# A change to a kernel

A Trainium2 kernel in raw Bass. Each change is traced through the code before it is run; then its result is given, and at the end why.

## The inputs

From the reference program:

~~~python
kernel_name = 'mk_xattn_ffn_d2_seqx_r8_a6c5c4'
~~~

The reference program's inputs, by name, type and shape:

~~~text
x: float32 [4, 256, 256]
ctx_2048: float32 [4, 256, 256]
itok_BxS_0_1023: int32 [4, 256]
mask_BxSxS2_ff0: float32 [4, 256, 256]
L0_xattn_wq: float32 [256, 256]
L0_xattn_bq: float32 [256]
L0_xattn_wk: float32 [256, 256]
L0_xattn_bk: float32 [256]
L0_xattn_wv: float32 [256, 256]
L0_xattn_bv: float32 [256]
L0_xattn_wo: float32 [256, 256]
L0_xattn_bo: float32 [256]
L0_ffn_Wg: float32 [8, 256, 256]
L0_ffn_Wu: float32 [8, 256, 256]
L0_ffn_Wd: float32 [8, 256, 256]
L0_ffn_Wr: float32 [256, 8]
L0_ffn_temperature: float32 [1]
L1_xattn_W_kvc: float32 [256, 64]
L1_xattn_W_dq: float32 [256, 96]
L1_xattn_W_uq: float32 [96, 2048]
L1_xattn_W_qr: float32 [96, 1024]
L1_xattn_W_uk: float32 [64, 2048]
L1_xattn_W_kr: float32 [64, 64]
L1_xattn_W_uv: float32 [64, 2048]
L1_xattn_W_o: float32 [2048, 256]
L1_ffn_ln1_w: float32 [256]
L1_ffn_ln2_w: float32 [256]
L1_ffn_Wq: float32 [256, 4096]
L1_ffn_Wk: float32 [256, 512]
L1_ffn_Wv: float32 [256, 512]
L1_ffn_Wo: float32 [4096, 256]
L1_ffn_Wr: float32 [256, 32]
L1_ffn_expert_bias: float32 [32]
L1_ffn_Wg: float32 [32, 256, 128]
L1_ffn_Wu: float32 [32, 256, 128]
L1_ffn_Wd: float32 [32, 128, 256]
L1_ffn_Wsg: float32 [256, 128]
L1_ffn_Wsu: float32 [256, 128]
L1_ffn_Wsd: float32 [128, 256]
~~~

## The kernel

This version passes the check below. Parts that the changes do not touch are left out, as marked.

~~~python
import math
from contextlib import ExitStack
import concourse.bass as bass
from concourse import mybir
F32 = mybir.dt.float32
F32R = mybir.dt.float32r
BF16 = mybir.dt.bfloat16
I32 = mybir.dt.int32
ALU = mybir.AluOpType
ACT = mybir.ActivationFunctionType
AX_X = mybir.AxisListType.X
P = 128
B, S, D = 4, 256, 256
TOK = B * S
NT = TOK // P
KD = D // P
MAGIC = 1.5 * 2.0 ** 23
NEG = -1e30
class Env:
    def __init__(self, nc, ctx, dram):
        self.nc, self.ctx, self.dram = nc, ctx, dram
        self.stage_ctx, self.stage_sems = ctx, []
    def sb(self, name, shape, dt=F32, ctx=None):
        return (ctx or self.ctx).enter_context(self.nc.sbuf_tensor(name, shape, dt))
    def sem(self, name):
        handle = self.stage_ctx.enter_context(self.nc.semaphore(name))
        self.stage_sems.append(handle)
        return handle
    def stage(self, build):
        with ExitStack() as self.stage_ctx:
# ... lines 31 to 33 left out
            runs, first = [], numbers[0]
            for a, b in zip(numbers, numbers[1:] + [None]):
                if b != a + 1:
                    runs.append(range(first, a + 1))
                    first = b
            with self.nc.Block() as block:
                @block.sync
                def _(sp):
                    for run in runs:
                        sp.sem_clear(run)
def tokens(t):
    return slice(t * P, (t + 1) * P)
def wait_from_one(eng, sem, value):
    if not isinstance(value, int) or value > 0:
        eng.wait_ge(sem, value)
def split3(pe, out, a, b, start, stop):
    (ah, al), (bh, bl) = a, b
# ... lines 51 to 56 stand in the diff
        sb = lambda n, s, d=F32: env.sb(f"{tag}_{n}", s, d, mem)
        self.stats = sb("bn_stats", [P, NT, 6])
        self.moments = sb("moments", [P, NT, 2])
        self.square = sb("square", [P, D]) if rms_weight is not None else None
        self.var_eps = sb("var_eps", [P, NT])
        self.rstd = sb("rstd", [P, NT])
        self.xn = sb("xn", [P, NT, D]) if dst is None else dst
        s = lambda n: env.sem(f"{tag}_{n}")
        self.s_stats, self.s_moments, self.s_var = s("stats_done"), s("moments_done"), s("var_done")
        self.s_rstd, self.s_xn = s("rstd_done"), s("xn_ready")
        self.s_tr, self.s_hi, self.s_lo = s("xT_in_psum"), s("xT_hi_ready"), s("xT_lo_ready")
    def scalar_stats(self, act):
        for t in range(NT):
            if t:
                act.wait_ge(self.s_stats, t)
            act.activation(self.square[:], self.e.x[:, t, :], ACT.Square,
                           accum_out=self.moments[:, t, 0:1]).then_inc(self.s_stats, 1)
    def vector_normalise(self, dve, kept=None):
        x = self.e.x
        if self.rms is None:
# ... lines 77 to 82 left out
            dve.tensor_scalar(self.var_eps[:], self.moments[:, :, 1], 1e-5, None, ALU.add).then_inc(self.s_var, 1)
        else:
            dve.wait_ge(self.s_stats, NT)
            dve.tensor_scalar(self.var_eps[:], self.moments[:, :, 0], 1.0 / D, 1e-5,
                              ALU.mult, ALU.add).then_inc(self.s_var, 1)
# ... lines 88 to 90 left out
        for t in range(NT):
            if self.rms is None:
                dve.tensor_scalar(self.xn[:, t, :], x[:, t, :], self.moments[:, t, 0:1], self.rstd[:, t:t + 1],
                                  ALU.subtract, ALU.mult).then_inc(self.s_xn, 1)
# ... lines 95 to 100 left out
    def tensor_transpose(self, pe, banks):
        for b in range(B):
# ... lines 103 to 106 left out
            for k in range(KD):
                for t in range(2):
                    last = pe.transpose(bank[:, k, t, :], self.xn[:, 2 * b + t, k * P:(k + 1) * P], self.e.ident[:])
            last.then_inc(self.s_tr, 1)
    def scalar_hi(self, act, banks, hi):
        for b in range(B):
            act.wait_ge(self.s_tr, b + 1)
            act.activation(hi[:, :, b * S:(b + 1) * S], banks[b % 2][:].rearrange("p (k q) -> p k q", k=KD),
                           ACT.Copy).then_inc(self.s_hi, 1)
    def vector_lo(self, dve, banks, hi, lo):
        for b in range(B):
            dve.wait_ge(self.s_hi, b + 1)
            cols = slice(b * S, (b + 1) * S)
            dve.tensor_tensor(lo[:, :, cols], banks[b % 2][:].rearrange("p (k q) -> p k q", k=KD),
                              hi[:, :, cols].bitcast(F32), ALU.subtract).then_inc(self.s_lo, 1)
# ... lines 122 to 125 left out
class Quant:
    def __init__(self, env, tag, mem, n):
        self.n = n
        self.scale, self.inv = env.sb(f"{tag}_scale", [P, n], F32, mem), env.sb(f"{tag}_inv", [P, n], F32, mem)
        self.work = env.sb(f"{tag}_work", [P, n, D], F32, mem)
        self.whole = env.sb(f"{tag}_whole", [P, n, D], BF16, mem)
        self.stepped, self.ready = env.sem(f"{tag}_stepped"), env.sem(f"{tag}_ready")
    def run(self, dve, rows):
        n = self.n
        dve.tensor_reduce(self.scale[:], rows, AX_X, ALU.max, apply_absolute_value=True).then_inc(self.stepped, 1)
        dve.wait_ge(self.stepped, 1)
        dve.tensor_scalar(self.scale[:], self.scale[:], 1.0 / QMAX, QEPS, ALU.mult, ALU.max).then_inc(self.stepped, 1)
        dve.wait_ge(self.stepped, 2)
        dve.reciprocal(self.inv[:], self.scale[:]).then_inc(self.stepped, 1)
# ... lines 140 to 147 left out
def quantised_attention(env):
    nc, dram, x = env.nc, env.dram, env.x
    bank = env.bank
    with ExitStack() as mem:
        sb = lambda n, s, d=F32: env.sb(f"qa_{n}", s, d, mem)
        sem = lambda n: env.sem(f"qa_{n}")
# ... lines 154 to 167 left out
        with ExitStack() as prep:
            sp_ = lambda n, s, d=F32: env.sb(f"qa_{n}", s, d, prep)
            norm = Norm(env, "qa", prep)
# ... lines 171 to 177 left out
            s_hi, s_lo, s_ones = sem("hi_ready"), sem("lo_ready"), sem("ones_ready")
            s_diag, s_rows, s_rowc = sem("diag_ready"), sem("w_rows_in_psum"), sem("w_rows_copied")
            s_wTp, s_wT, s_xTp, s_xT = sem("wT_in_psum"), sem("wT_ready"), sem("xqT_in_psum"), sem("xqT_ready")
            s_kv, s_kvc, s_q, s_qs, s_qb = (sem(n) for n in (
# ... lines 182 to 262 left out
        with ExitStack() as loop:
# ... lines 264 to 268 left out
            prob = sl("prob", [P, 4, 2, S])
            nmax, rsum, rinv = sl("nmax", [P, 4, 2]), sl("rsum", [P, 4, 2]), sl("rinv", [P, 4, 2])
            pT = sl("pT", [P, 2, HG0, S])
# ... lines 272 to 274 left out
            s_T, s_Ta, s_Tv = sem("qk_T_in_psum"), sem("q_and_low_keys_copied"), sem("high_keys_copied")
            s_s, s_sm, s_max, s_exp, s_inv = (sem(n) for n in (
                "scores_in_psum", "scores_masked", "max_ready", "exp_ready", "row_inverse_ready"))
            s_pT, s_pTa, s_pTv = sem("pT_in_psum"), sem("pT_copied_by_scalar"), sem("pT_copied_by_vector")
            s_o, s_oc, s_oT, s_done = sem("oT_in_psum"), sem("oT_copied"), sem("o_in_psum"), sem("o_ready")
# ... lines 280 to 302 left out
            def _(act):
                act.wait_ge(s_mask, 16)
                act.wait_ge(s_zero, 2)
                with act.Fori(0, B) as b:
                    with act.Fori(0, NG0) as g:
# ... lines 308 to 316 left out
                        for u in range(4):
                            act.wait_ge(s_max, 4 * it + u + 1)
                            for j in range(2):
                                act.activation(prob[:, u, j, :], prob[:, u, j, :], ACT.Exp, bias=nmax[:, u, j:j + 1],
                                               accum_out=rsum[:, u, j:j + 1]).then_inc(s_exp, 1)
# ... lines 322 to 407 left out
        with ExitStack() as fin:
# ... lines 409 to 411 left out
            s_oTp, s_oT2, s_y, s_ys, s_add = (sem(n) for n in (
# ... lines 413 to 447 left out
I = 128
CH = 512
NC = TOK // CH
RW = 33
def experts(env, tag, layer):
# ... lines 453 to 457 left out
    WCOLS = 2 * KD * I + D
    with ExitStack() as mem:
        sb = lambda n, s, d=F32: env.sb(f"{tag}_{n}", s, d, mem)
        sem = lambda n: env.sem(f"{tag}_{n}")
        rms_w = sb("rms_w", [P, D]) if layer else None
        norm = Norm(env, tag, mem, rms_w)
        h_hi, h_lo = sb("h_hi", [P, KD, TOK], F32R), sb("h_lo", [P, KD, TOK], F32R)
# ... lines 465 to 475 left out
        w_hi = [sb(f"w_hi{j}", [P, WCOLS], F32R) for j in range(2)]
        w_lo = [sb(f"w_lo{j}", [P, WCOLS], F32R) for j in range(2)]
# ... lines 478 to 490 left out
        s_const, s_wr, s_stage = sem("const_loaded"), sem("wr_split"), [sem(f"stage_loaded{j}") for j in range(2)]
# ... lines 492 to 495 left out
        s_hi, s_lo = sem("unit_hi_ready"), sem("unit_lo_ready")
# ... lines 497 to 500 left out
        s_add, s_twice = sem("residual_added"), sem("input_added_again")
        Y = env.bank[0:4]
# ... lines 503 to 655 left out
            def step(ins):
                steps[0] += 1
                ins.then_inc(s_wpart, 1)
                dve.wait_ge(s_wpart, steps[0])
# ... lines 660 to 776 left out
HG = 4
NG = H1 // HG
FW = KVC + RD
def latent_attention(env):
    nc, dram, x = env.nc, env.dram, env.x
    with ExitStack() as mem:
        sb = lambda n, s, d=F32: env.sb(f"la_{n}", s, d, mem)
        sem = lambda n: env.sem(f"la_{n}")
        bank = env.bank
# ... lines 786 to 791 left out
        bias = sb("bias", [P, NT, S], BF16)
# ... lines 793 to 797 left out
        s_val, s_qcp, s_qch, s_qcl = (sem(n) for n in ("vals_ready", "q_cT_in_psum", "q_cT_hi_ready", "q_cT_lo_ready"))
# ... lines 799 to 803 left out
        s_q, s_qc, s_rot, s_roped = sem("q_in_psum"), sem("q_copied"), sem("q_rotated"), sem("q_roped")
        s_qT, s_qTh, s_qTl = sem("qT_in_psum"), sem("qT_hi_ready"), sem("qT_lo_ready")
        s_s, s_max, s_exp, s_inv, s_prob = (sem(n) for n in (
            "scores_in_psum", "max_ready", "exp_ready", "row_inverse_ready", "prob_ready"))
        s_pT, s_pTh, s_pTl = sem("pT_in_psum"), sem("pT_hi_ready"), sem("pT_lo_ready")
        s_o, s_oh, s_ol = sem("oT_in_psum"), sem("oT_hi_ready"), sem("oT_lo_ready")
        s_y, s_add = sem("y_in_psum"), sem("residual_added")
        half = RD // 2
        SCALE = 1.0 / math.sqrt(HD1 + RD)
        with ExitStack() as prep:
            sb = lambda n, s, d=F32: env.sb(f"la_{n}", s, d, prep)
            norm = Norm(env, "la", prep)
# ... lines 816 to 824 left out
            h_hi, h_lo = sb("h_hi", [P, KD, TOK], F32R), sb("h_lo", [P, KD, TOK], F32R)
# ... lines 826 to 879 left out
            def _(dve):
# ... lines 881 to 901 left out
                for t in range(2):
                    cs = lambda v, lo, n: v[:, t, lo:lo + n].unsqueeze(1).broadcast_to([P, B, n])
# ... lines 904 to 924 left out
                for n in range(2):
                    dve.wait_ge(s_kTh, n + 1)
                    cols = slice(n * 512, (n + 1) * 512)
                    dve.tensor_tensor(kT_lo[:, cols], bank[4 + n][:], kT_hi[:, cols].bitcast(F32),
                                      ALU.subtract).then_inc(s_kTl, 1)
                for c in range(2):
                    dve.wait_ge(s_qch, c + 1)
                    cols = slice(c * 512, (c + 1) * 512)
# ... lines 933 to 937 left out
            def _(pe):
# ... lines 939 to 974 left out
                for c in range(2):
                    pe.wait_ge(norm.s_lo, 2 * c + 2)
                    cols = slice(c * 512, (c + 1) * 512)
# ... lines 978 to 986 left out
        sb = lambda n, s, d=F32: env.sb(f"la_{n}", s, d, mem)
# ... lines 988 to 990 left out
        rot_a, rot_b = sb("rot_a", [P, 2, HG, RD]), sb("rot_b", [P, 2, HG, RD])
        qT_hi, qT_lo = sb("qT_hi", [P, 2, HG, P], F32R), sb("qT_lo", [P, 2, HG, P], F32R)
        prob = sb("prob", [P, 4, 2, S])
        nmax, rsum, rinv = sb("nmax", [P, 4, 2]), sb("rsum", [P, 4, 2]), sb("rinv", [P, 4, 2])
        pT_hi, pT_lo = sb("pT_hi", [P, 2, HG, S], F32R), sb("pT_lo", [P, 2, HG, S], F32R)
        oT_hi, oT_lo = sb("oT_hi", [P, HG, S], F32R), sb("oT_lo", [P, HG, S], F32R)
# ... lines 997 to 1021 left out
        def _(act):
            with act.Fori(0, B * NG) as it:
# ... lines 1024 to 1030 left out
                for u in range(4):
                    act.wait_ge(s_max, 4 * it + u + 1)
                    for j in range(2):
                        act.activation(prob[:, u, j, :], bank[4 + u][:, j * S:(j + 1) * S], ACT.Exp,
                                       bias=nmax[:, u, j:j + 1], accum_out=rsum[:, u, j:j + 1]).then_inc(s_exp, 1)
# ... lines 1036 to 1044 left out
        def _(dve):
            with dve.Fori(0, B) as b:
                with dve.Fori(0, NG) as g:
                    it = b * NG + g
                    for t in range(2):
                        dve.wait_ge(s_qc, 2 * it + t + 1)
                        cs = lambda v, lo, n: v[:, t, lo:lo + n].unsqueeze(1).broadcast_to([P, HG, n])
                        dve.tensor_tensor(rot_a[:, t], q[:, t, :, KVC:], cs(key_cos, 0, RD), ALU.mult).then_inc(s_rot, 1)
                        dve.tensor_tensor(rot_b[:, t, :, 0:half], q[:, t, :, KVC + half:], cs(key_sin, 0, half),
                                          ALU.mult).then_inc(s_rot, 1)
                        dve.tensor_tensor(rot_b[:, t, :, half:], q[:, t, :, KVC:KVC + half], cs(key_sin, half, half),
                                          ALU.mult).then_inc(s_rot, 1)
                    for t in range(2):
                        dve.wait_ge(s_qTh, 2 * it + t + 1)
                        dve.tensor_tensor(qT_lo[:, t], bank[2 + t][:].rearrange("p (h n) -> p h n", h=HG),
                                          qT_hi[:, t].bitcast(F32), ALU.subtract).then_inc(s_qTl, 1)
                    def inverse(u):
                        dve.wait_ge(s_exp, 8 * it + 2 * u + 2)
                        dve.reciprocal(rinv[:, u, :], rsum[:, u, :]).then_inc(s_inv, 1)
                    def pT_low(u):
                        dve.wait_ge(s_pTh, 4 * it + u + 1)
                        dve.tensor_tensor(pT_view(pT_lo, u), bank[2 + u % 2][:].rearrange("p (k j n) -> p k j n", k=2, j=2),
                                          pT_view(pT_hi, u).bitcast(F32), ALU.subtract).then_inc(s_pTl, 1)
                    for u in range(4):
                        dve.wait_ge(s_s, 4 * it + u + 1)
                        dve.tensor_reduce(nmax[:, u, :], bank[4 + u][:].rearrange("p (j n) -> p j n", j=2), AX_X,
                                          ALU.max, negate=True).then_inc(s_max, 1)
# ... lines 1072 to 1076 left out
                    for j in range(2):
                        dve.wait_ge(s_oh, 2 * it + j + 1)
                        dve.tensor_tensor(oT_lo[:, 2 * j:2 * j + 2, :], bank[j][:].rearrange("p (h n) -> p h n", h=2),
                                          oT_hi[:, 2 * j:2 * j + 2, :].bitcast(F32), ALU.subtract).then_inc(s_ol, 1)
                    dve.wait_ge(s_y, it + 1)
                    rows2 = x[:, bass.ds(2 * b, 2), :]
                    dve.tensor_tensor(rows2, bank[4][:].rearrange("p (t d) -> p t d", t=2), rows2,
                                      ALU.add).then_inc(s_add, 1)
            dve.wait_ge(s_add, B * NG + 1)
        @block.tensor
        def _(pe):
            with pe.Fori(0, B) as b:
                with pe.Fori(0, NG) as g:
                    it = b * NG + g
                    pe.wait_ge(s_slot, 3 * b + 3)
                    cols = bass.ts(b, S)
                    pe.wait_ge(s_ol, 2 * it + 1)
                    for t in range(2):
                        last = split3(pe, bank[t][:], (qs_hi[:, tokens(t)], qs_lo[:, tokens(t)]),
                                      (wa_hi[:].rearrange("p h f -> p (h f)")[:, bass.ts(g, 512)],
                                       wa_lo[:].rearrange("p h f -> p (h f)")[:, bass.ts(g, 512)]), True, True)
                        last.then_inc(s_q, 1)
                    for t in range(2):
                        pe.wait_ge(s_roped, 2 * it + t + 1)
                        for h in range(HG):
                            last = pe.transpose(bank[2 + t][:, h * P:(h + 1) * P], q[:, t, h, :], env.ident[:])
                        last.then_inc(s_qT, 1)
                    pe.wait_ge(s_add, it + 1)
                    for u in range(4):
                        t, p = u // 2, u % 2
                        pe.wait_ge(s_qTl, 2 * it + t + 1)
                        for j in range(2):
                            h = 2 * p + j
                            out = bank[4 + u][:, j * S:(j + 1) * S]
                            split3(pe, out, (qT_hi[:, t, h, :], qT_lo[:, t, h, :]), (kT_hi[:, cols], kT_lo[:, cols]),
                                   True, False)
                            last = pe.matmul(out, env.ident_bf[:], bias[:].rearrange("p t n -> p (t n)")[:, bass.ds(b * 2 * S + t * S, S)],
                                             start=False, stop=True, skip_group_check=True)
                        last.then_inc(s_s, 1)
                    for u in range(4):
                        pe.wait_ge(s_prob, 4 * it + u + 1)
# ... lines 1118 to 1120 left out
                        for k in range(2):
                            for j in range(2):
                                last = pe.transpose(view[:, k, j, :], prob[:, u, j, k * P:(k + 1) * P], env.ident[:])
                        last.then_inc(s_pT, 1)
                    for p in range(2):
                        pe.wait_ge(s_pTl, 4 * it + 3 + p)
                        for k in range(2):
                            for part in (pT_hi, pT_lo):
                                last = pe.matmul(bank[p][:], vs[:, k, :],
                                                 part[:, k, 2 * p:2 * p + 2, :].rearrange("p h n -> p (h n)"),
                                                 start=k == 0 and part is pT_hi, stop=k == 1 and part is pT_lo)
                        last.then_inc(s_o, 1)
                    for t in range(2):
                        for h in range(HG):
                            if t == 0 and h % 2 == 0:
                                pe.wait_ge(s_ol, 2 * it + h // 2 + 2)
                            head = bass.ds(g * HG * D + h * D, D)
                            last = split3(pe, bank[4][:, t * D:(t + 1) * D], (oT_hi[:, h, tokens(t)], oT_lo[:, h, tokens(t)]),
                                          (c_hi[:].rearrange("p h d -> p (h d)")[:, head],
                                           c_lo[:].rearrange("p h d -> p (h d)")[:, head]), h == 0, h == HG - 1)
                    last.then_inc(s_y, 1)
# ... lines 1142 to 1147 stand in the diff
    half = HD // 2
    bank = env.bank
# ... lines 1150 to 1161 stand in the diff
                sp.dma_start(rms_w[:], dram["ln1_rows"]).then_inc(s_w, 16)
            @block.gpsimd
            def _(pool):
                pool.tensor_copy(env.x_in[:], x[:]).then_inc(s_keep, 1)
                layer_norm.gpsimd_rstd(pool)
                norm.gpsimd_rstd(pool)
            @block.scalar
            def _(act):
# ... lines 1170 to 1175 stand in the diff
                dve.wait_ge(s_w, 16)
# ... lines 1177 to 1182 stand in the diff
        cos, sin = sb("cos", [P, 2, HD]), sb("sin", [P, 2, HD])
        causal = sb("causal", [P, P], BF16)
        stage_w, stage_wo = sb("stage_w", [P, KD, QKV]), sb("stage_wo", [P, REP, D])
        w_hi, w_lo = sb("w_hi", [P, KD, QKV], F32R), sb("w_lo", [P, KD, QKV], F32R)
# ... lines 1187 to 1193 stand in the diff
        nmax, rsum, rinv = sb("nmax", [P, REP, 2]), sb("rsum", [P, REP, 2]), sb("rinv", [P, REP, 2])
        pT = sb("pT", [P, REP, S + P])
# ... lines 1196 to 1224 stand in the diff
                sp.dma_start(dst[:], dram[name]).then_inc(s_const, 16)
# ... lines 1226 to 1401 stand in the diff
        env.x = env.sb("x", [P, NT, D])
        env.x_in = env.sb("x_in", [P, NT, D])
        env.ident, env.ident_bf = env.sb("ident", [P, P]), env.sb("ident_bf", [P, P], BF16)
        env.minus_half = env.sb("minus_half", [P, NT])
        env.bank = [ctx.enter_context(nc.psum_tensor(f"bank{i}", [P, 512], F32)) for i in range(8)]
        s_in, s_out, s_half = env.sem("inputs_loaded"), env.sem("out_stored"), env.sem("minus_half_ready")
        with nc.Block() as block:
            @block.sync
            def _(sp):
                sp.dma_start(env.x[:], dram["x"]).then_inc(s_in, 16)
                sp.dma_start(env.ident[:], dram["ident"]).then_inc(s_in, 16)
                sp.dma_start(env.ident_bf[:], dram["ident_bf"]).then_inc(s_in, 16)
                sp.wait_ge(s_in, 48)
            @block.gpsimd
# ... lines 1416 to 1420 left out
        if "B" in stages:
# ... lines 1422 to 1424 left out
        if "D" in stages:
# ... lines 1426 to 1428 left out
        with nc.Block() as block:
            @block.sync
            def _(sp):
                sp.dma_start(out, env.x[:]).then_inc(s_out, 16)
                sp.wait_ge(s_out, 16)
def rows(v, n=128):
    import numpy as np
    return np.broadcast_to(v, (n,) + v.shape)
def layout(i):
# ... lines 1438 to 1444 left out
    d["ident"] = np.eye(P, dtype=np.float32)
    d["ident_bf"] = np.eye(P).astype(bf)
# ... lines 1447 to 1449 left out
    d["f0_weights"] = c(np.stack([unit_weights(g[e][:, f], u[e][:, f], w[e][f]) for e in range(8)
                                  for f in (slice(0, 128), slice(128, 256))]))
# ... lines 1452 to 1492 left out
def rotary(width):
    import numpy as np
    half = width // 2
# ... lines 1496 to 1499 left out
    cos, sin = np.cos(ang.astype(np.float64)), np.sin(ang.astype(np.float64))
    return lay(cos, cos), lay(-sin, sin)
def kernel(**inputs):
# ... lines 1503 to 1507 left out
    dram = {k[3:]: nc.dram_tensor(k, v.shape, mybir.dt.from_np(v.dtype), kind="ExternalInput").ap()
# ... lines 1509 to 1514 left out
~~~

## The check

Each version is built for the chip and then run in the instruction-level simulator with its race detector on. The run must end, and the outputs must be finite and agree with the reference within bounds. A version can fail by a data race, a semaphore race, a deadlock, NaN or inf, wrong values, a read of memory that it has not written, or a refusal by the build. The simulator fills memory that was never written with NaN and refuses most reads of bytes that still belong to an earlier tile.

## Change 1, to the kernel above

~~~diff
--- before.py
+++ after.py
@@ -51,6 +51,19 @@
     pe.matmul(out, ah, bh, start=start, stop=False, skip_group_check=True)
     pe.matmul(out, ah, bl, start=False, stop=False, skip_group_check=True)
     return pe.matmul(out, al, bh, start=False, stop=stop, skip_group_check=True)
+class Group:
+    def __init__(self, n, outer, inner):
+        self.n, self.outer, self.inner = n, outer, inner
+def pipelined(eng, outer, inner, begin, step, finish):
+    begin(Group(0, 0, 0))
+    with eng.Fori(0, outer - 1) as o:
+        with eng.Fori(0, inner - 1) as i:
+            step(Group(o * inner + i, o, i), Group(o * inner + i + 1, o, i + 1), False)
+        step(Group(o * inner + inner - 1, o, inner - 1), Group(o * inner + inner, o + 1, 0), True)
+    last = outer - 1
+    with eng.Fori(0, inner - 1) as i:
+        step(Group(last * inner + i, last, i), Group(last * inner + i + 1, last, i + 1), False)
+    finish(Group(outer * inner - 1, last, inner - 1))
 class Norm:
     def __init__(self, env, tag, mem, rms_weight=None, dst=None):
         self.e, self.tag, self.rms = env, tag, rms_weight
@@ -1142,6 +1155,7 @@
 NKV, REP, HD = 4, 8, 128
 QKV = (REP + 2) * HD
 NR = REP + 1
+TURNS = [(), (0, 1), (2, 3), (4, 5), (6,), (7,)]
 def grouped_attention(env):
     nc, dram, x = env.nc, env.dram, env.x
     SCALE = 1.0 / math.sqrt(HD)
@@ -1150,12 +1164,13 @@
     with ExitStack() as mem:
         sb = lambda n, s, d=F32: env.sb(f"ga_{n}", s, d, mem)
         sem = lambda n: env.sem(f"ga_{n}")
-        h_hi, h_lo = sb("h_hi", [P, KD, TOK], F32R), sb("h_lo", [P, KD, TOK], F32R)
+        h_hi, h_lo = sb("h_hi", [P, KD, TOK + S], F32R), sb("h_lo", [P, KD, TOK + S], F32R)
         with ExitStack() as prep:
             rms_w = env.sb("ga_rms_w", [P, D], F32, prep)
             layer_norm = Norm(env, "ga_ln", prep, dst=x)
             norm = Norm(env, "ga", prep, rms_w)
             s_w, s_keep = sem("norm_weight_loaded"), sem("input_kept")
+            s_hi_again, s_lo_again = sem("first_batch_hi_again"), sem("first_batch_lo_again")
             block = prep.enter_context(nc.Block())
             @block.sync
             def _(sp):
@@ -1170,6 +1185,9 @@
                 act.wait_ge(layer_norm.s_xn, NT)
                 norm.scalar_stats(act)
                 norm.scalar_hi(act, bank[0:2], h_hi)
+                act.wait_ge(norm.s_hi, 1)
+                act.activation(h_hi[:, :, TOK:], h_hi[:, :, 0:S].bitcast(F32), ACT.Copy).then_inc(s_hi_again, 1)
+                act.wait_ge(s_hi_again, 1)
             @block.vector
             def _(dve):
                 layer_norm.vector_normalise(dve, s_keep)
@@ -1177,6 +1195,8 @@
                 norm.vector_normalise(dve)
                 norm.vector_lo(dve, bank[0:2], h_hi, h_lo)
                 dve.wait_ge(norm.s_lo, B)
+                dve.tensor_copy(h_lo[:, :, TOK:], h_lo[:, :, 0:S]).then_inc(s_lo_again, 1)
+                dve.wait_ge(s_lo_again, 1)
             @block.tensor
             def _(pe):
                 norm.tensor_transpose(pe, bank[0:2])
@@ -1187,7 +1207,8 @@
         wo_hi, wo_lo = sb("wo_hi", [P, REP, D], F32R), sb("wo_lo", [P, REP, D], F32R)
         hs_hi, hs_lo = sb("hs_hi", [P, KD, S], F32R), sb("hs_lo", [P, KD, S], F32R)
         qkv = sb("qkv", [P, 2, QKV])
-        rot_a, rot_b = sb("rot_a", [P, NR, HD]), sb("rot_b", [P, NR, HD])
+        val = sb("val", [P, 2, HD])
+        rot = sb("rot", [P, NR, HD])
         roped = sb("roped", [P, 2, NR, HD])
         T_hi, T_lo = sb("T_hi", [P, NR, S], F32R), sb("T_lo", [P, NR, S], F32R)
         prob = sb("prob", [P, REP, P + S])
@@ -1196,29 +1217,21 @@
         oT_hi, oT_lo = sb("oT_hi", [P, REP, S], F32R), sb("oT_lo", [P, REP, S], F32R)
         s_const, s_stage, s_stwo = sem("constants_loaded"), sem("w_loaded"), sem("wo_loaded")
         s_whi, s_wlo = sem("w_hi_ready"), sem("w_lo_ready")
+        s_wohi, s_wolo = sem("wo_hi_ready"), sem("wo_lo_ready")
         s_hs = sem("batch_slot_ready")
         s_q, s_qc, s_rot, s_rope = sem("qkv_in_psum"), sem("qkv_copied"), sem("qkv_rotated"), sem("qkv_roped")
+        s_val = sem("values_ready")
         s_T, s_Th, s_Tl = sem("T_in_psum"), sem("T_hi_ready"), sem("T_lo_ready")
         s_s, s_max, s_exp, s_inv, s_prob = (sem(n) for n in (
             "scores_in_psum", "max_ready", "exp_ready", "row_inverse_ready", "prob_ready"))
         s_pT, s_pTc = sem("pT_in_psum"), sem("pT_copied")
         s_o, s_oh, s_ol = sem("oT_in_psum"), sem("oT_hi_ready"), sem("oT_lo_ready")
         s_y, s_add = sem("y_in_psum"), sem("residual_added")
-        CHUNKS = [(0, 512), (512, 512), (1024, 256)]
+        CHUNKS = [(1024, 256), (0, 512), (512, 512)]
         NCH = len(CHUNKS)
+        TILE_COLS = ((0, slice(0, P)), (1, slice(P, P + S)))
+        Y = bank[7]
         block = mem.enter_context(nc.Block())
-        def pT_copy(act, it, h):
-            act.wait_ge(s_pT, REP * it + h + 1)
-            act.activation(pT[:, h, :], bank[2 + h % 2][:, 0:S + P], ACT.Copy).then_inc(s_pTc, 1)
-        def turn(pe, it, h):
-            pe.wait_ge(s_prob, 2 * (REP * it + h) + 2)
-            if h == 0:
-                pe.wait_ge(s_Tl, 5 * it + 5)
-            if h >= 2:
-                pe.wait_ge(s_pTc, REP * it + h - 1)
-            for block_at, src in ((0, 0), (P, P), (S, S)):
-                last = pe.transpose(bank[2 + h % 2][:, block_at:block_at + P], prob[:, h, src:src + P], env.ident[:])
-            last.then_inc(s_pT, 1)
         @block.sync
         def _(sp):
             for dst, name in ((cos, "ga_cos"), (sin, "ga_sin"), (causal, "causal")):
@@ -1226,176 +1239,265 @@
             sp.dma_start(stage_w[:], dram["ga_w"][0]).then_inc(s_stage, 16)
             sp.dma_start(stage_wo[:], dram["ga_wo"][0]).then_inc(s_stwo, 16)
             with sp.Fori(0, NKV - 1) as g:
-                sp.wait_ge(s_whi, 2 * g + 1)
-                sp.wait_ge(s_wlo, 2 * g + 1)
+                sp.wait_ge(s_whi, NCH * g + NCH)
+                sp.wait_ge(s_wlo, NCH * g + NCH)
                 sp.dma_start(stage_w[:], dram["ga_w"][g + 1]).then_inc(s_stage, 16)
-                sp.wait_ge(s_whi, 2 * g + 2)
-                sp.wait_ge(s_wlo, 2 * g + 2)
+                sp.wait_ge(s_wohi, g + 1)
+                sp.wait_ge(s_wolo, g + 1)
                 sp.dma_start(stage_wo[:], dram["ga_wo"][g + 1]).then_inc(s_stwo, 16)
         @block.gpsimd
         def _(pool):
-            with pool.Fori(0, NKV) as g:
-                pool.wait_ge(s_whi, 2 * g + 1)
-                pool.tensor_tensor(w_lo[:], stage_w[:], w_hi[:].bitcast(F32), ALU.subtract).then_inc(s_wlo, 1)
-                pool.wait_ge(s_whi, 2 * g + 2)
-                pool.tensor_tensor(wo_lo[:], stage_wo[:], wo_hi[:].bitcast(F32), ALU.subtract).then_inc(s_wlo, 1)
-                with pool.Fori(0, B) as b:
-                    it = g * B + b
-                    for t in range(2):
-                        pool.wait_ge(s_rot, 6 * it + 3 * t + 3)
-                        pool.tensor_tensor(roped[:, t], rot_a[:], rot_b[:], ALU.add).then_inc(s_rope, 1)
-                    for h in range(REP):
-                        pool.wait_ge(s_inv, REP * it + h + 1)
-                        for t, cols in ((0, slice(0, P)), (1, slice(P, P + S))):
-                            n = cols.stop - cols.start
-                            pool.tensor_tensor(prob[:, h, cols], prob[:, h, cols],
-                                               rinv[:, h, t:t + 1].broadcast_to([P, n]),
-                                               ALU.mult).then_inc(s_prob, 1)
+            def wo_low(g):
+                pool.wait_ge(s_wohi, g + 1)
+                pool.tensor_tensor(wo_lo[:], stage_wo[:], wo_hi[:].bitcast(F32), ALU.subtract).then_inc(s_wolo, 1)
+            def normalise(n):
+                for h in range(REP):
+                    pool.wait_ge(s_inv, REP * n + h + 1)
+                    for t, cols in TILE_COLS:
+                        pool.tensor_tensor(prob[:, h, cols], prob[:, h, cols],
+                                           rinv[:, h, t:t + 1].broadcast_to([P, cols.stop - cols.start]),
+                                           ALU.mult).then_inc(s_prob, 1)
+            def step(cur, nxt, edge):
+                normalise(nxt.n)
+                if edge:
+                    wo_low(nxt.outer)
+            wo_low(0)
+            normalise(0)
+            pipelined(pool, NKV, B, lambda first: None, step, lambda last: None)
         @block.scalar
         def _(act):
-            with act.Fori(0, NKV) as g:
-                act.wait_ge(s_add, B * g + 1)
+            def w_high(g):
                 act.wait_ge(s_stage, 16 * g + 16)
-                act.activation(w_hi[:], stage_w[:], ACT.Copy).then_inc(s_whi, 1)
+                wait_from_one(act, s_q, 2 * NCH * B * g)
+                for lo, w in CHUNKS:
+                    act.activation(w_hi[:, :, lo:lo + w], stage_w[:, :, lo:lo + w], ACT.Copy).then_inc(s_whi, 1)
+            def wo_high(g):
                 act.wait_ge(s_stwo, 16 * g + 16)
-                act.activation(wo_hi[:], stage_wo[:], ACT.Copy).then_inc(s_whi, 1)
-                with act.Fori(0, B) as b:
-                    it = g * B + b
-                    for t in range(2):
-                        for n, (lo, w) in enumerate(CHUNKS):
-                            act.wait_ge(s_q, 2 * NCH * it + NCH * t + n + 1)
-                            act.activation(qkv[:, t, lo:lo + w], bank[(NCH * t + n) % 2][:, 0:w],
-                                           ACT.Copy).then_inc(s_qc, 1)
-                    act.wait_ge(s_T, 5 * it + 1)
-                    act.activation(T_hi[:, REP, :], bank[2][:, 0:S], ACT.Copy).then_inc(s_Th, 1)
-                    for n in range(4):
-                        act.wait_ge(s_T, 5 * it + n + 2)
-                        act.activation(T_hi[:, 2 * n:2 * n + 2, :], bank[3 - n % 2][:].rearrange("p (h n) -> p h n", h=2),
-                                       ACT.Copy, scale=SCALE).then_inc(s_Th, 1)
-                    for h in range(REP):
-                        act.wait_ge(s_max, 2 * (REP * it + h) + 2)
-                        for t, cols in ((0, slice(0, P)), (1, slice(P, P + S))):
-                            act.activation(prob[:, h, cols], bank[4 + h % 4][:, t * S:t * S + (t + 1) * P], ACT.Exp,
-                                           bias=nmax[:, h, t:t + 1], accum_out=rsum[:, h, t:t + 1]).then_inc(s_exp, 1)
-                        if h >= 3:
-                            pT_copy(act, it, h - 3)
-                    for h in range(REP - 3, REP):
-                        pT_copy(act, it, h)
-                    for p in range(4):
-                        act.wait_ge(s_o, 4 * it + p + 1)
-                        act.activation(oT_hi[:, 2 * p:2 * p + 2, :], bank[p % 2][:].rearrange("p (h n) -> p h n", h=2),
-                                       ACT.Copy).then_inc(s_oh, 1)
+                wait_from_one(act, s_y, B * g)
+                act.activation(wo_hi[:], stage_wo[:], ACT.Copy).then_inc(s_wohi, 1)
+            def project(n, m):
+                t, (lo, w) = m // NCH, CHUNKS[m % NCH]
+                act.wait_ge(s_q, 2 * NCH * n + m + 1)
+                if m == 0:
+                    wait_from_one(act, s_val, n)
+                act.activation(qkv[:, t, lo:lo + w], bank[m % 2][:, 0:w], ACT.Copy).then_inc(s_qc, 1)
+            def pT_copy(n, h):
+                act.wait_ge(s_pT, REP * n + h + 1)
+                act.activation(pT[:, h, :], bank[2 + h % 2][:, 0:S + P], ACT.Copy).then_inc(s_pTc, 1)
+            def outputs(n):
+                for p in range(4):
+                    act.wait_ge(s_o, 4 * n + p + 1)
+                    act.activation(oT_hi[:, 2 * p:2 * p + 2, :], bank[p % 2][:].rearrange("p (h n) -> p h n", h=2),
+                                   ACT.Copy).then_inc(s_oh, 1)
+            def turned(n):
+                act.wait_ge(s_T, 5 * n + 1)
+                act.activation(T_hi[:, REP, :], bank[2][:, 0:S], ACT.Copy).then_inc(s_Th, 1)
+                for i in range(4):
+                    act.wait_ge(s_T, 5 * n + i + 2)
+                    act.activation(T_hi[:, 2 * i:2 * i + 2, :], bank[3 - i % 2][:].rearrange("p (h n) -> p h n", h=2),
+                                   ACT.Copy, scale=SCALE).then_inc(s_Th, 1)
+            def exps(n):
+                for h in range(REP):
+                    act.wait_ge(s_max, 2 * (REP * n + h) + 2)
+                    for t, cols in TILE_COLS:
+                        act.activation(prob[:, h, cols], bank[4 + h % 4][:, t * S:t * S + (t + 1) * P], ACT.Exp,
+                                       bias=nmax[:, h, t:t + 1], accum_out=rsum[:, h, t:t + 1]).then_inc(s_exp, 1)
+            def begin(first):
+                w_high(0)
+                for m in range(2 * NCH):
+                    project(0, m)
+                wo_high(0)
+                turned(0)
+                exps(0)
+            def step(cur, nxt, edge):
+                if edge:
+                    w_high(nxt.outer)
+                for m in range(2 * NCH):
+                    project(nxt.n, m)
+                    for h in TURNS[m]:
+                        pT_copy(cur.n, h)
+                outputs(cur.n)
+                turned(nxt.n)
+                exps(nxt.n)
+                if edge:
+                    wo_high(nxt.outer)
+            def finish(last):
+                for h in range(REP):
+                    pT_copy(last.n, h)
+                outputs(last.n)
+            pipelined(act, NKV, B, begin, step, finish)
         @block.vector
         def _(dve):
-            dve.memset(nmax[:, 0, :], 0.0).then_inc(s_ol, 1)
-            dve.memset(nmax[:, 1, :], 0.0).then_inc(s_add, 1)
-            dve.wait_ge(s_const, 48)
-            with dve.Fori(0, NKV) as g:
-                with dve.Fori(0, B) as b:
-                    it = g * B + b
-                    dve.wait_ge(s_add, it + 1)
-                    dve.tensor_copy(hs_hi[:], h_hi[:, :, bass.ts(b, S)]).then_inc(s_hs, 1)
-                    dve.tensor_copy(hs_lo[:], h_lo[:, :, bass.ts(b, S)]).then_inc(s_hs, 1)
+            def w_low(g):
+                for n, (lo, w) in enumerate(CHUNKS):
+                    dve.wait_ge(s_whi, NCH * g + n + 1)
+                    dve.tensor_tensor(w_lo[:, :, lo:lo + w], stage_w[:, :, lo:lo + w], w_hi[:, :, lo:lo + w].bitcast(F32),
+                                      ALU.subtract).then_inc(s_wlo, 1)
+            def batch_slot(n, b):
+                wait_from_one(dve, s_q, 2 * NCH * n)
+                dve.tensor_copy(hs_hi[:], h_hi[:, :, bass.ds(b * S, S)]).then_inc(s_hs, 1)
+                dve.tensor_copy(hs_lo[:], h_lo[:, :, bass.ds(b * S, S)]).then_inc(s_hs, 1)
+            def rope(n):
+                for t in range(2):
+                    dve.wait_ge(s_qc, 2 * NCH * n + NCH * t + NCH)
+                    q3 = qkv[:, t, 0:NR * HD].rearrange("p (h f) -> p h f", h=NR)
+                    cs = lambda v, lo, w: v[:, t, lo:lo + w].unsqueeze(1).broadcast_to([P, NR, w])
+                    dve.tensor_tensor(roped[:, t], q3, cs(cos, 0, HD), ALU.mult).then_inc(s_rot, 1)
+                    wait_from_one(dve, s_rope, 2 * n + t)
+                    dve.tensor_tensor(rot[:, :, 0:half], q3[:, :, half:], cs(sin, 0, half), ALU.mult).then_inc(s_rot, 1)
+                    dve.tensor_tensor(rot[:, :, half:], q3[:, :, 0:half], cs(sin, half, half), ALU.mult).then_inc(s_rot, 1)
+                    dve.wait_ge(s_rot, 6 * n + 3 * t + 3)
+                    dve.tensor_tensor(roped[:, t], roped[:, t], rot[:], ALU.add).then_inc(s_rope, 1)
+            def outputs_low(n):
+                for p in range(4):
+                    dve.wait_ge(s_oh, 4 * n + p + 1)
+                    dve.tensor_tensor(oT_lo[:, 2 * p:2 * p + 2, :], bank[p % 2][:].rearrange("p (h n) -> p h n", h=2),
+                                      oT_hi[:, 2 * p:2 * p + 2, :].bitcast(F32), ALU.subtract).then_inc(s_ol, 1)
+            def turned_low(n):
+                dve.wait_ge(s_Th, 5 * n + 1)
+                dve.tensor_tensor(T_lo[:, REP, :], bank[2][:, 0:S], T_hi[:, REP, :].bitcast(F32),
+                                  ALU.subtract).then_inc(s_Tl, 1)
+                for i in range(4):
+                    dve.wait_ge(s_Th, 5 * n + i + 2)
+                    dve.scalar_tensor_tensor(T_lo[:, 2 * i:2 * i + 2, :],
+                                             bank[3 - i % 2][:].rearrange("p (h n) -> p h n", h=2), SCALE,
+                                             T_hi[:, 2 * i:2 * i + 2, :].bitcast(F32),
+                                             ALU.mult, ALU.subtract).then_inc(s_Tl, 1)
+            def maxima(n):
+                def inverse(h):
+                    dve.wait_ge(s_exp, 2 * (REP * n + h) + 2)
+                    dve.reciprocal(rinv[:, h, :], rsum[:, h, :]).then_inc(s_inv, 1)
+                for h in range(REP):
+                    dve.wait_ge(s_s, REP * n + h + 1)
                     for t in range(2):
-                        dve.wait_ge(s_qc, 2 * NCH * it + NCH * t + NCH)
-                        if t:
-                            dve.wait_ge(s_rope, 2 * it + 1)
-                        q3 = qkv[:, t, 0:NR * HD].rearrange("p (h f) -> p h f", h=NR)
-                        cs = lambda v, lo, n: v[:, t, lo:lo + n].unsqueeze(1).broadcast_to([P, NR, n])
-                        dve.tensor_tensor(rot_a[:], q3, cs(cos, 0, HD), ALU.mult).then_inc(s_rot, 1)
-                        dve.tensor_tensor(rot_b[:, :, 0:half], q3[:, :, half:], cs(sin, 0, half), ALU.mult).then_inc(s_rot, 1)
-                        dve.tensor_tensor(rot_b[:, :, half:], q3[:, :, 0:half], cs(sin, half, half), ALU.mult).then_inc(s_rot, 1)
-                    dve.wait_ge(s_Th, 5 * it + 1)
-                    dve.tensor_tensor(T_lo[:, REP, :], bank[2][:, 0:S], T_hi[:, REP, :].bitcast(F32),
-                                      ALU.subtract).then_inc(s_Tl, 1)
-                    for n in range(4):
-                        dve.wait_ge(s_Th, 5 * it + n + 2)
-                        dve.scalar_tensor_tensor(T_lo[:, 2 * n:2 * n + 2, :],
-                                                 bank[3 - n % 2][:].rearrange("p (h n) -> p h n", h=2), SCALE,
-                                                 T_hi[:, 2 * n:2 * n + 2, :].bitcast(F32),
-                                                 ALU.mult, ALU.subtract).then_inc(s_Tl, 1)
-                    def inverse(h):
-                        dve.wait_ge(s_exp, 2 * (REP * it + h) + 2)
-                        dve.reciprocal(rinv[:, h, :], rsum[:, h, :]).then_inc(s_inv, 1)
-                    for h in range(REP):
-                        dve.wait_ge(s_s, REP * it + h + 1)
-                        for t in range(2):
-                            dve.tensor_reduce(nmax[:, h, t:t + 1], bank[4 + h % 4][:, t * S:t * S + (t + 1) * P], AX_X,
-                                              ALU.max, negate=True).then_inc(s_max, 1)
-                        if h >= 1:
-                            inverse(h - 1)
-                    inverse(REP - 1)
-                    for p in range(4):
-                        dve.wait_ge(s_oh, 4 * it + p + 1)
-                        dve.tensor_tensor(oT_lo[:, 2 * p:2 * p + 2, :], bank[p % 2][:].rearrange("p (h n) -> p h n", h=2),
-                                          oT_hi[:, 2 * p:2 * p + 2, :].bitcast(F32), ALU.subtract).then_inc(s_ol, 1)
-                    dve.wait_ge(s_y, it + 1)
-                    rows2 = x[:, bass.ds(2 * b, 2), :]
-                    dve.tensor_tensor(rows2, bank[4][:].rearrange("p (t d) -> p t d", t=2), rows2,
-                                      ALU.add).then_inc(s_add, 1)
-            dve.wait_ge(s_add, B * NKV + 1)
+                        dve.tensor_reduce(nmax[:, h, t:t + 1], bank[4 + h % 4][:, t * S:t * S + (t + 1) * P], AX_X,
+                                          ALU.max, negate=True).then_inc(s_max, 1)
+                    if h >= 2:
+                        inverse(h - 2)
+                inverse(REP - 2)
+                inverse(REP - 1)
+            def keep_values(n):
+                wait_from_one(dve, s_o, 4 * n)
+                dve.tensor_copy(val[:], qkv[:, :, NR * HD:]).then_inc(s_val, 1)
+            def residual(n, b):
+                dve.wait_ge(s_y, n + 1)
+                rows2 = x[:, bass.ds(2 * b, 2), :]
+                dve.tensor_tensor(rows2, Y[:].rearrange("p (t d) -> p t d", t=2), rows2, ALU.add).then_inc(s_add, 1)
+            def begin(first):
+                dve.wait_ge(s_const, 48)
+                batch_slot(0, 0)
+                w_low(0)
+                rope(0)
+                keep_values(0)
+                batch_slot(1, 1)
+                turned_low(0)
+                maxima(0)
+            def step(cur, nxt, edge):
+                if edge:
+                    w_low(nxt.outer)
+                rope(nxt.n)
+                batch_slot(nxt.n + 1, nxt.inner + 1)
+                outputs_low(cur.n)
+                keep_values(nxt.n)
+                turned_low(nxt.n)
+                residual(cur.n, cur.inner)
+                maxima(nxt.n)
+            def finish(last):
+                outputs_low(last.n)
+                residual(last.n, last.inner)
+            pipelined(dve, NKV, B, begin, step, finish)
+            dve.wait_ge(s_add, B * NKV)
         @block.tensor
         def _(pe):
-            pe.wait_ge(s_const, 48)
-            with pe.Fori(0, NKV) as g:
-                with pe.Fori(0, B) as b:
-                    it = g * B + b
-                    pe.wait_ge(s_wlo, 2 * g + 2)
-                    pe.wait_ge(s_hs, 2 * it + 2)
-                    pe.wait_ge(s_ol, 4 * it + 1)
+            def project(nxt, m):
+                n = nxt.n
+                t, (lo, w) = m // NCH, CHUNKS[m % NCH]
+                if m == 0:
+                    pe.wait_ge(s_hs, 2 * n + 2)
+                if m < NCH:
+                    pe.wait_ge(s_wlo, NCH * nxt.outer + m + 1)
+                if m >= 2:
+                    pe.wait_ge(s_qc, 2 * NCH * n + m - 1)
+                for k in range(KD):
+                    last = split3(pe, bank[m % 2][:, 0:w], (hs_hi[:, k, tokens(t)], hs_lo[:, k, tokens(t)]),
+                                  (w_hi[:, k, lo:lo + w], w_lo[:, k, lo:lo + w]), k == 0, k == KD - 1)
+                last.then_inc(s_q, 1)
+            def turn_probs(n, h):
+                pe.wait_ge(s_prob, 2 * (REP * n + h) + 2)
+                if h >= 2:
+                    pe.wait_ge(s_pTc, REP * n + h - 1)
+                for to, src in ((0, 0), (P, P), (S, S)):
+                    last = pe.transpose(bank[2 + h % 2][:, to:to + P], prob[:, h, src:src + P], env.ident[:])
+                last.then_inc(s_pT, 1)
+            def attend(n):
+                pe.wait_ge(s_val, n + 1)
+                for p in range(4):
+                    pe.wait_ge(s_pTc, REP * n + 2 * p + 2)
+                    if p >= 2:
+                        pe.wait_ge(s_ol, 4 * n + p - 1)
+                    o3 = bank[p % 2][:].rearrange("p (h n) -> p h n", h=2)
+                    pe.matmul(bank[p % 2][:], val[:, 0, :], pT[:, 2 * p:2 * p + 2, 0:S],
+                              start=True, stop=False, skip_group_check=True)
+                    pe.matmul(o3[:, :, P:], val[:, 1, :], pT[:, 2 * p:2 * p + 2, S:],
+                              start=False, stop=True, skip_group_check=True).then_inc(s_o, 1)
+            def turn_heads(n):
+                for t in range(2):
+                    pe.wait_ge(s_rope, 2 * n + t + 1)
+                    last = pe.transpose(bank[2][:, t * P:(t + 1) * P], roped[:, t, REP, :], env.ident[:])
+                last.then_inc(s_T, 1)
+                for i in range(4):
+                    if i >= 1:
+                        pe.wait_ge(s_Tl, 5 * n + i)
+                    for j in range(2):
+                        for t in range(2):
+                            last = pe.transpose(bank[3 - i % 2][:, j * S + t * P:j * S + (t + 1) * P],
+                                                roped[:, t, 2 * i + j, :], env.ident[:])
+                    last.then_inc(s_T, 1)
+            def output(n):
+                for t in range(2):
+                    for h in range(REP):
+                        if t == 0 and h % 2 == 0:
+                            pe.wait_ge(s_ol, 4 * n + h // 2 + 1)
+                        last = split3(pe, Y[:, t * D:(t + 1) * D], (oT_hi[:, h, tokens(t)], oT_lo[:, h, tokens(t)]),
+                                      (wo_hi[:, h, :], wo_lo[:, h, :]), h == 0, h == REP - 1)
+                last.then_inc(s_y, 1)
+            def scores(n):
+                for h in range(REP):
+                    if h == 3:
+                        wait_from_one(pe, s_add, n)
+                    if h >= 4:
+                        pe.wait_ge(s_exp, 2 * (REP * n + h - 4) + 2)
+                    pe.wait_ge(s_Tl, 5 * n + 2 + h // 2)
                     for t in range(2):
-                        for n, (lo, w) in enumerate(CHUNKS):
-                            m = NCH * t + n
-                            if m >= 2:
-                                pe.wait_ge(s_qc, 2 * NCH * it + m - 1)
-                            for k in range(KD):
-                                last = split3(pe, bank[m % 2][:, 0:w], (hs_hi[:, k, tokens(t)], hs_lo[:, k, tokens(t)]),
-                                              (w_hi[:, k, lo:lo + w], w_lo[:, k, lo:lo + w]), k == 0, k == KD - 1)
-                            last.then_inc(s_q, 1)
-                    pe.wait_ge(s_rope, 2 * it + 2)
-                    for t in range(2):
-                        last = pe.transpose(bank[2][:, t * P:(t + 1) * P], roped[:, t, REP, :], env.ident[:])
-                    last.then_inc(s_T, 1)
-                    for n in range(4):
-                        if n >= 1:
-                            pe.wait_ge(s_Tl, 5 * it + n)
-                        for j in range(2):
-                            for t in range(2):
-                                last = pe.transpose(bank[3 - n % 2][:, j * S + t * P:j * S + (t + 1) * P],
-                                                    roped[:, t, 2 * n + j, :], env.ident[:])
-                        last.then_inc(s_T, 1)
-                    pe.wait_ge(s_add, it + 1)
-                    for h in range(REP):
-                        if h >= 4:
-                            pe.wait_ge(s_exp, 2 * (REP * it + h - 4) + 2)
-                        pe.wait_ge(s_Tl, 5 * it + 2 + h // 2)
-                        for t in range(2):
-                            out = bank[4 + h % 4][:, t * S:(t + 1) * S]
-                            split3(pe, out, (T_hi[:, h, tokens(t)], T_lo[:, h, tokens(t)]),
-                                   (T_hi[:, REP, :], T_lo[:, REP, :]), True, False)
-                            last = pe.matmul(out[:, t * P:(t + 1) * P], env.ident_bf[:], causal[:], start=False, stop=True,
-                                             skip_group_check=True)
-                        last.then_inc(s_s, 1)
-                        if h >= 3:
-                            turn(pe, it, h - 3)
-                    for h in range(REP - 3, REP):
-                        turn(pe, it, h)
-                    for p in range(4):
-                        pe.wait_ge(s_pTc, REP * it + 2 * p + 2)
-                        if p >= 2:
-                            pe.wait_ge(s_ol, 4 * it + p)
-                        o3 = bank[p % 2][:].rearrange("p (h n) -> p h n", h=2)
-                        pe.matmul(bank[p % 2][:], qkv[:, 0, NR * HD:], pT[:, 2 * p:2 * p + 2, 0:S],
-                                  start=True, stop=False, skip_group_check=True)
-                        pe.matmul(o3[:, :, P:], qkv[:, 1, NR * HD:], pT[:, 2 * p:2 * p + 2, S:],
-                                  start=False, stop=True, skip_group_check=True).then_inc(s_o, 1)
-                    for t in range(2):
-                        for h in range(REP):
-                            if t == 0 and h % 2 == 0:
-                                pe.wait_ge(s_ol, 4 * it + h // 2 + 2)
-                            last = split3(pe, bank[4][:, t * D:(t + 1) * D], (oT_hi[:, h, tokens(t)], oT_lo[:, h, tokens(t)]),
-                                          (wo_hi[:, h, :], wo_lo[:, h, :]), h == 0, h == REP - 1)
-                    last.then_inc(s_y, 1)
+                        out = bank[4 + h % 4][:, t * S:(t + 1) * S]
+                        split3(pe, out, (T_hi[:, h, tokens(t)], T_lo[:, h, tokens(t)]),
+                               (T_hi[:, REP, :], T_lo[:, REP, :]), True, False)
+                        last = pe.matmul(out[:, t * P:(t + 1) * P], env.ident_bf[:], causal[:], start=False, stop=True,
+                                         skip_group_check=True)
+                    last.then_inc(s_s, 1)
+            def begin(first):
+                pe.wait_ge(s_const, 48)
+                for m in range(2 * NCH):
+                    project(first, m)
+                turn_heads(0)
+                scores(0)
+            def step(cur, nxt, edge):
+                for m in range(2 * NCH):
+                    project(nxt, m)
+                    for h in TURNS[m]:
+                        turn_probs(cur.n, h)
+                attend(cur.n)
+                turn_heads(nxt.n)
+                pe.wait_ge(s_wolo, cur.outer + 1)
+                output(cur.n)
+                scores(nxt.n)
+            def finish(last):
+                for h in range(REP):
+                    turn_probs(last.n, h)
+                attend(last.n)
+                pe.wait_ge(s_wolo, NKV)
+                output(last.n)
+            pipelined(pe, NKV, B, begin, step, finish)
 def program(nc, dram, out, stages=("A", "B", "C", "D", "E")):
     with ExitStack() as ctx:
         env = Env(nc, ctx, dram)
~~~

### Trace

1. Hunks in order.
 - `Group` and `pipelined` are new loop helpers: `begin`, peeled `step`s, `finish`.
 - `TURNS` lists the prob transposes that follow each projection chunk m.
 - `h_hi`, `h_lo` grow to TOK + S columns. The prep block copies batch 0 to columns TOK: on ScalarE and VectorE, with `s_hi_again`, `s_lo_again`.
 - `rot_a`/`rot_b` become `rot`; `val` is new.
 - `s_wohi`, `s_wolo`, `s_val` are new; CHUNKS is reordered; `Y = bank[7]`.
 - SP waits for `stage_w` now count chunks, all NCH of a group at once, and those for `stage_wo` use `s_wohi`, `s_wolo`. GpSimd loses `w_lo` and the rope add.
 - ScalarE, VectorE and TensorE are rewritten so that group nxt is projected while group cur is finished. Banks 0/1 hold projections and oT, banks 2/3 hold pT and T, banks 4..7 hold scores, bank 7 also Y.

2. Loop coverage. With outer = inner = 4: o = 0..2 gives three inner steps and one edge each (12), the tail gives 3, and `begin` gives group 0: groups 0..15. `batch_slot(nxt.n + 1, nxt.inner + 1)` has inner + 1 at most 4, so columns 1024..1279 of a 1280-wide buffer. Is that block written? Yes: `act.activation(h_hi[:, :, TOK:], h_hi[:, :, 0:S].bitcast(F32), ...)` after `act.wait_ge(norm.s_hi, 1)`, and the `h_lo` copy after `dve.wait_ge(norm.s_lo, B)`. Batch 0 is also the right batch for inner = 4. Both copies are waited for in their block. In bounds and written.

3. Space. The main phase adds 4096 (h) + 1024 (`val`) − 4608 (one rot buffer) = 512 bytes per partition. The sum of the printed buffers is about 184,000 bytes, against about 208 KiB usable. It fits.

4. Weights. `w_high(g)` waits for the stage load and for `s_q` at 24g, so every projection of the earlier groups has read `w_hi`. The stage load for g waits for `s_wlo` at 3g, so VectorE has finished reading the old `w_hi`. `w_low` follows `s_whi`, and TensorE waits `s_wlo` at 3·outer + m + 1 for m < 3; m = 3..5 reuse those chunks. `wo_high(g)` waits `s_y` at 4g, `wo_low` waits `s_wohi`, and `output` waits `s_wolo`. At the edge `output(cur)` precedes `scores(nxt)`, so ScalarE's `wo_high(nxt.outer)`, after `exps(nxt.n)`, gets its `s_y`. No cycle there.

5. `hs`, `qkv`, `val`. `batch_slot(n)` waits `s_q` at 6n, past all readers of the old slot. The last call is batch_slot(16, 4), which waits for 96 = 16·6 and is met. ScalarE's first projection copy waits `s_val` at n, given after `rope` of the previous group in VectorE's queue, so `qkv` is free. `keep_values(n)` waits `s_o` at 4n, past `attend(n − 1)`. These close.

6. Rope. `roped[:, t]` is written with the cosine product, then `dve.wait_ge(s_rot, 6 * n + 3 * t + 3)` covers all three products before the in-place add. `rot` is reused after `s_rope` at 2n + t. The former `roped` was read by TensorE's transposes, whose `s_T` reached VectorE through `s_Th` in `turned_low`. Closed.

7. Removed memsets. They only biased `s_ol` and `s_add` by one; the new counts have no bias (`s_ol` at 4n + p − 1 for p = 2 means p = 0 subtracted; the final `s_add` is 16). `nmax` is fully written by the reductions. Consistent.

8. Banks 4..7. `output(cur)` writes bank 7 after all `s_prob` of cur, hence after `s_inv` and `s_exp`. `scores` at h = 3 waits `s_add` at n, so Y has been read; h ≥ 4 waits `s_exp`. VectorE runs `residual(cur)` before `maxima(nxt)`, so that wait is met.

9. Banks 2/3. `turn_heads(nxt)` follows `attend(cur)`, whose p = 3 waits `s_pTc` at 8n + 8: all pT copied. The next `turn_probs` follows `scores`, which waited for `s_Tl` at 5n + 5. Closed.

10. Banks 0/1, start of a step. `project(nxt, 0)` and `project(nxt, 1)` have no PSUM wait. For the first step, `turn_heads(0)` waited `s_rope`, which followed `s_qc` = 6. Later, `output` waited `s_ol` at 4n + 4. Safe. m = 2..5 wait `s_qc` at 6n + m − 1, that is, chunk m − 2 copied out.

11. Banks 0/1, from projection to `attend(cur)`. Who orders ScalarE's copies of chunks 4 and 5 before `attend` overwrites these banks? Take the first step, cur = 0, nxt = 1.
 - TensorE's tail: `project(nxt, 4)` into bank 0, turn 6, `project(nxt, 5)` into bank 1, turn 7, then `attend(0)`.
 - `project(nxt, 5)` waits `s_qc` at 6 + 4 = 10: chunks 0..3 of group 1 copied.
 - Turn 7 waits `s_pTc` at 6: pT of heads 0..5 copied.
 - `attend` p = 0 waits `s_val` at 1, met by `keep_values(0)` in `begin`, and `s_pTc` at 2, already met.
 - It then issues `pe.matmul(bank[p % 2][:], val[:, 0, :], ..., start=True, ...)` over all of bank 0.

 ScalarE's order is project 3, pT 4, pT 5, project 4, pT 6, project 5, pT 7, from `TURNS = [(), (0, 1), (2, 3), (4, 5), (6,), (7,)]`. So `s_pTc` = 6 comes before `act.activation(qkv[:, t, lo:lo + w], bank[m % 2][:, 0:w], ...)` for m = 4, and nothing TensorE has waited for covers that read.

12. Could another chain close it? `s_prob` at 16 for turn 7 comes from GpSimd normalising group 0, behind only `begin`'s exps. `s_val` for nxt is not awaited here. `s_rope` for nxt, which would imply all six copies, is awaited only in `turn_heads`, after `attend`. For p = 1, bank 1 has the same gap: `s_pTc` at 4 says nothing of chunk 5. Only p = 3, at `s_pTc` = 8, implies both copies, too late.

13. Consequence. After pT 5 is copied, ScalarE starts a 512-column copy from bank 0 while TensorE needs only three transposes before it may write bank 0. The Trainium skill's PSUM page says a TensorE write and a ScalarE read in one bank × quadrant at once collide, and that accesses must be guarded by semaphore. The page also makes matmuls land in issue order, which orders TensorE's own writes but not ScalarE's read. All 15 steps have this gap.

14. Remaining reuse. pT is rewritten after `outputs` saw `s_o`; `oT_hi` is rewritten after `s_o` of the next `attend`, behind `output` in TensorE's order; `prob` is rewritten after every pT copy. No other gap, no deadlock and no unwritten read found.

15. Forecast: the build goes through, `begin` runs cleanly, and in the first pipelined step the detector should report the unordered pair on bank 0 (or bank 1), ScalarE's projection copy against `attend`'s matmul. Wrong `qkv` values would be a later effect of the same fault. The absent order holds on every schedule, so a data race ranks first.

Verdict before the run: it fails with a data race (chance of passing: 5 in 100).

### Result

The version failed with a data race.

~~~text
PsumBankConflict: PSUM bank conflict (core 0): Activation READ(bank0) and the earlier PE WRITE(bank0) both use PSUM bank 0, partitions 0-31, and nothing orders them: the earlier instruction is PE instruction #3293 and engine Activation is only synchronized with PE instructions through #3279.
Prior Instruction I-4418 :  PE Matmult out=[dt.float32@bank0_set+128:[[512, 128], [256, 2], [1, 128]]] in=[dt.float32@ga_pT_set+256:[[3072, 128], [384, 2], [1, 128]], dt.float32@ga_val_set+128:[[256, 128], [1, 128]]] start_tensor_calc=False stop_tensor_calc=True tile_size=(128, 128) tile_position=(0, 0)  update:S[ga_oT_in_psum]++1
Current Instruction I-2888 : ACT Activation wait:S[ga_qkv_in_psum]>=R[Activation_tmp_2885] out=[dt.float32@ga_qkv_set+1280:[[2560, 128], [1, 512]]] in=[dt.float32@bank0_set:[[512, 128], [1, 512]], 0, 1, 0] func=ActivationFunctionType.Copy  update:S[ga_qkv_copied]++1
~~~

## Trying a fix

Step 11 found this fault: Activation's read of `bank0` into `ga_qkv_set+1280` is projection chunk 4, and PE #3293, update `ga_oT_in_psum`, is `attend`'s second matmul for p = 0. A repair must put all six `s_qc` increments of the next group before `attend(cur.n)`, covering bank 1 too.

~~~diff
--- before.py
+++ after.py
@@ -1487,4 +1487,5 @@
                     for h in TURNS[m]:
                         turn_probs(cur.n, h)
+                pe.wait_ge(s_qc, 2 * NCH * nxt.n + 2 * NCH)
                 attend(cur.n)
                 turn_heads(nxt.n)
~~~

Chunks 4 and 5 are now copied out before either bank is overwritten. `finish` needs no new wait, since the last `step` already awaited 96. ScalarE reaches project 5 needing only `s_q` and turns 0 to 6, all issued earlier by TensorE, so no cycle appears. No buffer grows. The remaining risk is a second fault hidden behind the first, in the reused buffers or the numbers; the recount of the other banks found none. Chance of passing: 88 in 100.

The patched version passed the check.

The run confirms the added `s_qc` wait and shows no other fault in the simulator; the patched version was not run on a chip. It cures the fault. It orders slightly more than the fault needs: p = 0 also waits for chunk 5, though bank 0 needs only chunk 4. So a repair need not put all six increments before the first matmul of `attend`, as the text before the run says it must. The forecast says ScalarE reaches project 5 "needing only `s_q` and turns 0 to 6"; `project` also waits `s_val` at m = 0, already met by `keep_values(cur.n)`, and at an edge `w_high` waits `s_stage` and `s_q`, neither of which depends on the new wait.

## Why change 1 failed

A TensorE write to a PSUM bank × quadrant has to be ordered after another engine's last read of what it held, here by a wait, directly or through a count that is given only after that read; a count of other copies that can be met before the read is no substitute. Before the change `pe.wait_ge(s_rope, 2 * it + 2)`, met only after both tiles were copied, preceded the p matmuls. On a chip, by the PSUM page, an overlap collides and corrupts reads, and an earlier write destroys the projection.

The trace in hindsight. Steps 11 and 13 decided it and hold: the missing `s_qc` order, p = 0 and chunk 4 are what the message shows. Step 12 is false in "Only p = 3, at `s_pTc` = 8, implies both copies". For cur = 0, p = 2 waits `s_ol` at 1; that subtraction follows `s_oh`, which ScalarE gives after project 5 and pT 7, and also VectorE's own `rope(nxt)`. So p = 2 is already ordered, and only p = 0 and p = 1 are exposed.

The message does not report the bank 1 pair, nor which of the 15 steps was reached. The patched version's pass settles the remaining closings for the simulator.

To carry over. When a group's projection is pipelined ahead of the previous group's matmuls on the same PSUM banks, check that the writer waits for the last evacuating copies. A wait that once implied this, such as one on a downstream rope, may now come after the write.
